# A change to a kernel

A Trainium2 kernel in raw Bass. Each change is traced through the code before it is run; then its result is given, and at the end why.

## The inputs

From the reference program:

~~~python
kernel_name = 'mk_gnn_resnorm_d4_gnn_r64_0a89d3'
~~~

The reference program's inputs, by name, type and shape:

~~~text
x: float32 [100000, 48]
src: int32 [25000]
dst: int32 [25000]
edge_attr_40: float32 [25000, 40]
edge_attr_48: float32 [25000, 48]
edge_weight: float32 [25000]
node_type_119: int32 [100000]
node_vec: float32 [100000]
L0_gnn_eps: float32 [1]
L1_gnn_W: float32 [48, 48]
L1_gnn_b: float32 [48]
L2_gnn_W: float32 [48, 48]
L2_gnn_b: float32 [48]
L3_gnn_W1: float32 [48, 40]
L3_gnn_b1: float32 [48]
L3_gnn_W2: float32 [48, 48]
L3_gnn_b2: float32 [48]
L3_gnn_emb: float32 [119, 32]
L3_gnn_adaptW: float32 [32, 32]
L3_gnn_gamma: float32 [48]
L3_gnn_beta: float32 [48]
~~~

## The kernel

This version passes the check below. Parts that the changes do not touch are left out, as marked.

~~~python
from contextlib import ExitStack, contextmanager
import concourse.bass as bass
from concourse import mybir
P = 128
D = 48
N = 100000
CN = 784
NP = P * CN
E = 25000
CE = 196
EP = P * CE
R = 28
H = 14
NBLK = CE // R
DBLK = CN // R
PER = DBLK // NBLK
XW = 52
RW = 98
A_DIM = 40
Z = 120
G = 32
EPS = 1e-5
# ... lines 23 to 31 left out
    def __init__(self, sem, step=1):
        self.sem, self.step, self.n, self.turn = sem, step, 0, 0
    def add(self):
        self.n += self.step
        return self.step
    def up(self, times=1):
        self.n += self.step * times
        return self.now()
    def now(self):
        return self.turn + self.n
def sort_turns():
    now, turns = 0, []
# ... lines 44 to 49 left out
        now = (now + min(m, 8)) % 2
    return turns, now
@contextmanager
def loop(eng, times, per):
    with eng.Fori(0, times) as i:
        before = {c: c.n for c in per}
        for c, k in per.items():
            c.turn = i * (k * c.step)
        yield i
        for c, k in per.items():
            assert c.n - before[c] == k * c.step, (c.sem, c.n - before[c], k * c.step)
            c.turn = 0
    for c, k in per.items():
        c.n = before[c] + times * k * c.step
def bass_gnn(nc, A, OUT):
    ALU, ACT, X = mybir.AluOpType, mybir.ActivationFunctionType, mybir.AxisListType.X
    ctx = ExitStack()
    with ctx:
        def sb(name, shape, dt=F32):
            return ctx.enter_context(nc.sbuf_tensor(name, shape, dt))
        def ps(name):
            return ctx.enter_context(nc.psum_tensor(name, [P, 512], F32))
# ... lines 72 to 76 left out
        X1 = dram("x1_table", [NP, D])
        Y1 = dram("y1_table", [NP, D])
# ... lines 79 to 83 left out
        def blk(table, k, w=D):
            return table.rearrange("(p c) d -> p c d", p=P)[:, bass.ds(k * R, R), 0:w]
        MG = sb("MG", [P, 1 + CE, D])
        M = MG[:, 1:1 + CE, :]
        XS = sb("XS", [P, CE, D])
        GX = sb("GX", [P, CE, D + 2])
        ring = sb("ring", [P, 2, H, RW])
        idx = sb("idx", [P, 2, H], I32)
        stage = sb("stage", [P, 2, H, D])
        din = sb("din", [P, 2, R * XW])
        du = sb("du", [P, 2, R, D])
        sq = sb("sq", [P, 2, R, D])
        do = sb("do", [P, 2, R, D])
        su = sb("su", [P, R, D])
# ... lines 98 to 103 stand in the diff
        dstI = sb("dstI", [P, CE], I32)
        dstS = sb("dstS", [P, CE], I32)
        key = sb("key", [P, CE])
        keyn = sb("keyn", [P, CE])
        cont = sb("cont", [P, CE])
# ... lines 109 to 121 left out
        ident = sb("ident", [P, P])
        identb = sb("identb", [P, P], BF16)
# ... lines 124 to 126 left out
        w1b = sb("w1b", [97, 96])
# ... lines 128 to 130 left out
        wm2 = sb("wm2", [D + 1, D])
        embw = sb("embw", [Z, G])
        embT = sb("embT", [G, Z])
        adT = sb("adT", [G, G])
        eaw = sb("eaw", [Z, G])
        rows = sb("rows", [P, 3, D])
        c2e = sb("c2e", [P, 1])
        lneps = sb("lneps", [P, 1])
        psgn = sb("psgn", [P, 8])
        pos = sb("pos", [P, SORT_C], I32)
        va = sb("va", [P, SORT_C])
        vb = sb("vb", [P, SORT_C])
# ... lines 143 to 153 stand in the diff
            "p (c z) -> p c z", z=Z)
        zbs = du[:, :, :, :].rearrange("p h c d -> p (h c d)")[:, 1700:1700 + CE // 2].bitcast(BF16)
        zbd = du[:, :, :, :].rearrange("p h c d -> p (h c d)")[:, 1800:1800 + CE // 2].bitcast(BF16)
        ea = din[:, 0, 0:R * A_DIM].rearrange("p (c a) -> p c a", a=A_DIM)
# ... lines 158 to 167 stand in the diff
        cib = sb("cib", [P, R])
# ... lines 169 to 176 stand in the diff
            "hot", "counted", "deg_done", "col_ready", "xa_ld0", "xa_ld1", "xa_done",
            "ld0", "ld1", "in_free", "out_ready", "st0", "st1", "short_done",
            "centered", "squared", "var_ready", "std_ready",
# ... lines 180 to 186 left out
        def views(*names):
            return [Count(S[n], 16 if n in FROM_DMA else 1) for n in names]
        block = ctx.enter_context(nc.Block())
        @block.sync
        def _(sp):
            consts, edges, ea48 = views("consts", "edges", "ea48")
            for to, of in ((srcI[:, :], A["src"][1:EP + 1]), (dstI[:, :], A["dst"][1:EP + 1]),
                           (t0[:, :].bitcast(I32), A["dst"][2:EP + 2]), (cnt[:, :].bitcast(I32), A["dst"][0:EP]),
                           (ew, A["ew"])):
                sp.dma_start(to, of.rearrange("(p c) -> p c", p=P)).then_inc(edges.sem, edges.add())
            sp.dma_start(vb[0:SORT_P, :].bitcast(I32), A["src"][1:EP + 1].rearrange("(p c) -> p c", p=SORT_P)).then_inc(edges.sem, edges.add())
# ... lines 198 to 205 left out
            ld, st = views("ld0", "ld1"), views("st0", "st1")
# ... lines 207 to 209 left out
                sp.dma_start(din[:, h, :], blk(A["xaux"], k, XW).rearrange("p c d -> p (c d)")).then_inc(xld[h].sem, xld[h].add())
# ... lines 211 to 215 left out
            with loop(sp, DBLK // 2 - 1, {xld[0]: 1, xld[1]: 1, st[0]: 1, st[1]: 1, col_ready: 2}) as i:
                for h in range(2):
                    xa_store(h, 2 * i + h)
                for h in range(2):
                    sp.wait_ge(st[h].sem, st[h].now())
# ... lines 221 to 223 left out
            for h in range(2):
                sp.wait_ge(st[h].sem, st[h].now())
            sp.sem_inc(S["xa_done"], 1)
            in_free, out_ready = views("in_free", "out_ready")
            def load(h, k, table, w):
                sp.wait_ge(in_free.sem, in_free.up())
                sp.dma_start(din[:, h, 0:R * w], blk(table, k, w).rearrange("p c d -> p (c d)")).then_inc(ld[h].sem, ld[h].add())
            def store(h, k, tables):
                sp.wait_ge(out_ready.sem, out_ready.up())
                for buf, table in tables:
                    sp.dma_start(blk(table, k), buf[:, h, :, :]).then_inc(st[h].sem, st[h].add())
            def dense(table, w, tables, before=None):
                if before:
                    before()
                for h in range(2):
                    load(h, h, table, w)
# ... lines 240 to 254 stand in the diff
                sp.wait_ge(mfree.sem, mfree.up())
                sp.dma_start(ea, A["ea40"].rearrange("(p c) a -> p c a", p=P)[:, bass.ds(i * R, R), :]).then_inc(mld.sem, mld.add())
            rec_ready, rec_st = views("rec_ready", "rec_st")
# ... lines 258 to 261 left out
            sp.dma_start(recv[:, :, 0:D], M).then_inc(rec_st.sem, rec_st.add())
# ... lines 263 to 276 left out
        def _(pool):
            own, = views("pool")
            fill, sc = views("fill0", "fill1"), views("sc0", "sc1")
            ring_free, rows_ready = views("ring_free", "rows_ready")
# ... lines 281 to 306 left out
                        pool.sem_inc(S["stage_free"], 1)
# ... lines 308 to 314 left out
                pool.sem_inc(S["stage_free"], 1)
# ... lines 316 to 336 left out
        def _(act):
            own, = views("act")
            fill = views("fill0", "fill1")
            centered, var_ready, xs_free, rows_new, stage_free, scanned = views(
                "centered", "var_ready", "xs_free", "rows_new", "stage_free", "scanned")
            trans, ask = views("trans", "ask_act")
            act.wait_ge(S["init"], 1)
            act.wait_ge(S["consts"], 16 * 18)
            act.sem_inc(S["ring_free"], 2)
            act.sem_inc(S["stage_free"], 2)
            def take(h, uses, also=None):
                act.wait_ge(fill[h].sem, fill[h].up(H))
                for to, of in uses:
                    nc.scalar.activation(to, of, ACT.Copy).then_inc(own.sem, own.add())
                act.wait_ge(own.sem, own.now())
                if also:
# ... lines 353 to 368 stand in the diff
                                         ).then_inc(S["hT_ready"], 1)
            def to_stage(of, i):
                act.wait_ge(rows_new.sem, rows_new.up())
                for h in range(2):
                    act.wait_ge(stage_free.sem, stage_free.up())
                    nc.scalar.activation(stage[:, h, :, :], of[:, bass.ds((2 * i + h) * H, H), :], ACT.Copy
                                         ).then_inc(S["rows_ready"], 1)
            def function(of, what=ACT.Sqrt):
                act.wait_ge(ask.sem, ask.up())
                nc.scalar.activation(of, of, what).then_inc(S["act_done"], 1)
            pair = [(0, du[:, 0, :, :]), (1, du[:, 1, :, :])]
# ... lines 380 to 385 left out
            with loop(act, NBLK, {own: 8, fill[0]: H, fill[1]: H, xs_free: 2, centered: PER + 1,
                                  var_ready: PER + 1, ask: 1}) as i:
                act.wait_ge(xs_free.sem, xs_free.up(2))
                for h in range(2):
                    cols = bass.ds((2 * i + h) * H, H)
                    take(h, [(XS[:, cols, :], ring[:, h, :, 0:D]),
                             (nv[:, cols], ring[:, h, :, D]),
# ... lines 393 to 422 stand in the diff
                evacuate()
                norm(pair[:1])
# ... lines 425 to 427 left out
            with loop(act, NBLK, {own: 2, fill[0]: H, fill[1]: H, centered: PER, var_ready: PER}) as i:
                for h in range(2):
                    cols = bass.ds((2 * i + h) * H, H)
# ... lines 431 to 450 stand in the diff
                norm([(0, su[:, :, :])])
                to_stage(XS, i)
        @block.tensor
        def _(pe):
            T = nc.tensor
            hot, ask, h_ready, hT_ready, mm_used = views("hot", "ask_pe", "h_ready", "hT_ready", "mm_used")
            ld = views("ld0", "ld1")
            pe.wait_ge(S["consts"], 16 * 18)
            pe.wait_ge(S["init"], 1)
            def flip():
                pe.wait_ge(ask.sem, ask.up())
                T.transpose(psG[0:D + 1, 0:P], tail[:, :], ident[:, :]).then_inc(S["pe_done"], 1)
# ... lines 463 to 485 stand in the diff
                    last = T.matmul((psA, psB)[c][:, 0:CN // 2], ohp[:, g, :],
# ... lines 487 to 544 stand in the diff
            for n in sort_turns()[0]:
                pe.wait_ge(ask.sem, ask.up())
                for h in range(2):
                    last = T.transpose(psT[0][:, h * P:(h + 1) * P], (vb, va)[n][:, h * P:(h + 1) * P], ident[:, :])
                last.then_inc(S["pe_done"], 1)
# ... lines 550 to 556 left out
        def _(dve):
            V = nc.vector
            own, = views("dve")
            def one(instruction):
                instruction.then_inc(own.sem, own.add())
                dve.wait_ge(own.sem, own.now())
            def along(t, w=D):
                return t.unsqueeze(2).broadcast_to([P, t.shape[1], w])
            def down(t, n=R):
                return t.unsqueeze(1).broadcast_to([P, n, t.shape[1]])
# ... lines 567 to 572 stand in the diff
                dve.wait_ge(act_done.sem, act_done.up())
            def ask_pe():
                dve.sem_inc(S["ask_pe"], 1)
                dve.wait_ge(pe_done.sem, pe_done.up())
            V.memset(hT[:, :, :], 1.0).then_inc(own.sem, own.add())
            V.memset(lneps[:, :], EPS).then_inc(own.sem, own.add())
            V.memset(zero1[:, :], 0.0).then_inc(own.sem, own.add())
            V.memset(MG[:, 0:1, :], 0.0).then_inc(own.sem, own.add())
            dve.wait_ge(S["consts"], 16 * 18)
# ... lines 582 to 588 stand in the diff
            def flipped(to, column):
# ... lines 590 to 616 left out
            one(V.tensor_scalar(tmpf, colf, 0.0, None, ALU.is_lt))
            V.tensor_tensor(parf, parf, tmpf, ALU.subtract).then_inc(own.sem, own.add())
            one(V.scalar_tensor_tensor(colf, tmpf, float(CN), colf, ALU.mult, ALU.add))
# ... lines 620 to 633 stand in the diff
                cols = bass.ds(c * H, H)
                for f in range(D):
                    V.tensor_tensor_scan(M[:, cols, f], cont[:, cols], of(f), MG[:, bass.ds(c * H, 1), f],
                                            ALU.mult, ALU.add).then_inc(own.sem, own.add())
                dve.wait_ge(own.sem, own.now())
            dve.wait_ge(S["ea48"], 16)
            with loop(dve, DBLK // 2, {own: 2 + D, xld[0]: 1, xld[1]: 1, kept: 1, st[0]: 1, st[1]: 1}) as i:
                for h in range(2):
                    dve.wait_ge(xld[h].sem, xld[h].up())
                    V.tensor_copy(din[:, h, :].rearrange("p (c w) -> p c w", w=XW)[:, :, D + 3],
                                  deg[:, bass.ds((2 * i + h) * R, R)]).then_inc(S["col_ready"], 1)
                    st[h].n += 16
                dve.wait_ge(kept.sem, kept.up())
# ... lines 647 to 656 left out
            def carries(with_counts):
                V.memset(shT[:, 0:1], 0.0).then_inc(own.sem, own.add())
                V.tensor_copy(tail[:, 0:D], M[:, CE - 1, :]).then_inc(own.sem, own.add())
# ... lines 660 to 666 left out
                    one(V.scalar_tensor_tensor(cnt[:, :], pre[:, :], carry[:, D:D + 1], cnt[:, :], ALU.mult, ALU.add))
# ... lines 668 to 674 stand in the diff
                for h, x, u, out in units:
                    V.scalar_tensor_tensor(u, along(mu[:, h, :]), -1.0 / D, x, ALU.mult, ALU.add
# ... lines 677 to 689 stand in the diff
            DO = [do[:, h, :, :] for h in range(2)]
            pair = [(h, DU[h], DU[h], DO[h]) for h in range(2)]
            def wide(h, w):
                return din[:, h, 0:R * w].rearrange("p (c w) -> p c w", w=w)[:, :, 0:D]
# ... lines 694 to 712 stand in the diff
                cols = bass.ds(i * R, R)
# ... lines 714 to 716 left out
                V.reciprocal(cib[:, :], cib[:, :]).then_inc(own.sem, own.add())
# ... lines 718 to 720 left out
                dve.sem_inc(S["rows_new"], 1)
            def taken(h, x):
                for g in range(4):
# ... lines 724 to 743 stand in the diff
            V.tensor_copy(zbs, zs[:, :]).then_inc(own.sem, own.add())
            V.tensor_copy(zbd, zd[:, :]).then_inc(own.sem, own.add())
            V.memset(h1T, 1.0).then_inc(own.sem, own.add())
# ... lines 747 to 749 left out
            ask_act()
# ... lines 751 to 778 stand in the diff
            dve.sem_inc(S["rec_ready"], 1)
# ... lines 780 to 784 left out
            ask_act()
            one(V.reciprocal(t1[:, :], t1[:, :]))
# ... lines 787 to 798 stand in the diff
            one(V.tensor_tensor(M, XS[:, :, :], along(end[:, :]), ALU.mult))
            one(V.tensor_scalar(t0[:, :], end[:, :], -1.0, 1.0, ALU.mult, ALU.add))
            for f in range(D):
                V.tensor_tensor_scan(M[:, ::-1, f], t0[:, ::-1], M[:, ::-1, f], 0.0, ALU.mult, ALU.add).then_inc(own.sem, own.add())
# ... lines 803 to 870 left out
            one(V.tensor_copy(srcI[:, :], key[:, :]))
# ... lines 872 to 913 stand in the diff
            ask_act()
            one(V.reciprocal(t0[:, :], t0[:, :]))
# ... lines 916 to 929 stand in the diff
            one(V.tensor_scalar(t0[:, :], cnt[:, :], 1e-8, None, ALU.max))
            one(V.reciprocal(t0[:, :], t0[:, :]))
            with loop(dve, NBLK, {own: 2 + 2 + 3 + 2 * NORM1, squared: 2, std_ready: 2}) as i:
# ... lines 933 to 941 left out
                dve.sem_inc(S["rows_new"], 1)
def kernel(**inputs):
# ... lines 944 to 962 left out
    xaux = np.zeros((NP, XW), f32)
# ... lines 964 to 970 left out
        now = (place >> (m - 8)) & 1 if m < 15 else 0
        psgn[:, m - 8] = (1 - 2 * now) * (1 - 2 * ((place >> (m - 9)) & 1))
    arrays = {
# ... lines 974 to 977 left out
        "iota": np.tile(np.arange(CN, dtype=np.int16), (P, 1)),
# ... lines 979 to 996 left out
~~~

## The check

Each version is built for the chip and then run in the instruction-level simulator with its race detector on. The run must end, and the outputs must be finite and agree with the reference within bounds. A version can fail by a data race, a semaphore race, a deadlock, NaN or inf, wrong values, a read of memory that it has not written, or a refusal by the build. The simulator fills memory that was never written with NaN and refuses most reads of bytes that still belong to an earlier tile.

## Change 1, to the kernel above

~~~diff
--- before.py
+++ after.py
@@ -98,6 +98,8 @@
         hT = sb("hT", [97, 2, 512])
         mu = sb("mu", [P, 2, R])
         var = sb("var", [P, 2, R])
+        std = sb("std", [P, 2, R])
+        c2s = sb("c2s", [P, 1])
         srs = sb("srs", [P, 2, R])
         deg = sb("deg", [P, CN])
         srcI = sb("srcI", [P, CE], I32)
@@ -143,11 +145,12 @@
         zero1 = sb("zero1", [P, 1])
         gflat = GX[:, :, :].rearrange("p c w -> p (c w)")
         iota = gflat[:, 0:CN // 2].bitcast(I16)
-        ohc = gflat[:, 400:400 + CN].bitcast(BF16).rearrange("p (h c) -> p h c", h=2)
-        ohp = gflat[:, 1200:1200 + P].bitcast(BF16).rearrange("p (h c) -> p h c", h=2)
-        colf = gflat[:, 1400:1400 + CE]
-        parf = gflat[:, 1600:1600 + CE]
-        tmpf = gflat[:, 1800:1800 + CE]
+        ohc = gflat[:, 400:400 + 2 * CN].bitcast(BF16).rearrange("p (h c) -> p h c", h=4)
+        ohp = gflat[:, 2000:2000 + 2 * P].bitcast(BF16).rearrange("p (h c) -> p h c", h=4)
+        colf = gflat[:, 2300:2300 + CE]
+        parf = gflat[:, 2500:2500 + CE]
+        tmpf = gflat[:, 2700:2700 + CE]
+        dy = gflat[:, 3000:3000 + 2 * R * D].rearrange("p (h c d) -> p h c d", h=2, d=D)
         ohs = du[:, :, :, :].rearrange("p h c d -> p (h c d)")[:, 0:R * Z // 2].bitcast(BF16).rearrange(
             "p (c z) -> p c z", z=Z)
         ohd = sq[:, :, :, :].rearrange("p h c d -> p (h c d)")[:, 0:R * Z // 2].bitcast(BF16).rearrange(
@@ -158,10 +161,9 @@
         doflat = do[:, :, :, :].rearrange("p h c d -> p (h c d)")
         eaT = doflat[0:A_DIM, 0:512]
         h1T = doflat[0:D + 1, 512:1024]
-        zT = doflat[0:Z, 1024:1536]
-        zT2 = doflat[0:Z, 1536:2048]
-        ejs = doflat[:, 2048:2048 + 4 * G].rearrange("p (c g) -> p c g", g=G)
-        prod = doflat[:, 2200:2200 + 4 * G].rearrange("p (c g) -> p c g", g=G)
+        zT = doflat[0:Z, 1024:2048]
+        ejs = [doflat[:, 2048 + 128 * k:2048 + 128 * k + 4 * G].rearrange("p (c g) -> p c g", g=G) for k in range(2)]
+        prod = sq[:, 1, R - 4:R, 0:G]
         gsum = doflat[:, 2400:2400 + 4 * D].rearrange("p (c d) -> p c d", d=D)
         lg = sb("lg", [P, 4])
         iotaz = sb("iotaz", [P, Z], BF16)
@@ -169,8 +171,8 @@
         restT = sb("restT", [D + 1, P])
         ew = t1[:, :]
         psT = [ps("psT0"), ps("psT1")]
-        psO = [ps("psO0"), ps("psO1")]
         psA, psB, psC, psG = ps("psA"), ps("psB"), ps("psC"), ps("psG")
+        psO = [ps("psO0"), ps("psO1"), psA, psB]
         S = {n: sem(n) for n in (
             "dve", "act", "pool",
             "consts", "edges", "ea48", "init", "pool_turns", "pe_turns",
@@ -240,15 +242,15 @@
                 with loop(sp, DBLK // 2 - 1, {ld[0]: 1, ld[1]: 1, in_free: 2, out_ready: 2,
                                               st[0]: len(tables), st[1]: len(tables)}) as i:
                     for h in range(2):
+                        load(h, 2 * i + 2 + h, table, w)
+                    for h in range(2):
                         store(h, 2 * i + h, tables)
-                    for h in range(2):
-                        load(h, 2 * i + 2 + h, table, w)
                 for h in range(2):
                     store(h, DBLK - 2 + h, tables)
                 for h in range(2):
                     sp.wait_ge(st[h].sem, st[h].now())
                 sp.sem_inc(S["short_done"], 1)
-            dense(A["xaux"], XW, [(do, X1), (du, Y1)])
+            dense(A["xaux"], XW, [(do, X1), (dy, Y1)])
             dense(X1, D, [(do, X2)])
             mld, mfree = views("mlp_ld", "mlp_free")
             with loop(sp, NBLK, {mld: 1, mfree: 1}) as i:
@@ -353,16 +355,20 @@
                     act.wait_ge(also.sem, also.up())
                 act.sem_inc(S["ring_free"], 1)
                 act.sem_inc(S["kept"], 1)
-            def norm(units):
+            def squares(units):
                 for h, u in units:
                     act.wait_ge(centered.sem, centered.up())
                     nc.scalar.activation(sq[:, h, :, :], u, ACT.Square).then_inc(S["squared"], 1)
+            def roots(units, scale=1.0 / D):
                 for h, u in units:
                     act.wait_ge(var_ready.sem, var_ready.up())
-                    nc.scalar.activation(var[:, h, :], var[:, h, :], ACT.Sqrt, bias=lneps[:, 0:1],
-                                         scale=1.0 / D).then_inc(S["std_ready"], 1)
-            def evacuate():
-                for g in range(4):
+                    nc.scalar.activation(std[:, h, :], var[:, h, :], ACT.Sqrt, bias=lneps[:, 0:1],
+                                         scale=scale).then_inc(S["std_ready"], 1)
+            def norm(units, scale=1.0 / D):
+                squares(units)
+                roots(units, scale)
+            def evacuate(groups=range(4)):
+                for g in groups:
                     w = 256 if g == 3 else 512
                     act.wait_ge(trans.sem, trans.up())
                     nc.scalar.activation(hT[0:96, g % 2, 0:w], psT[g % 2][0:96, 0:w], ACT.Copy
@@ -393,30 +399,41 @@
                              (zd[:, cols], ring[:, h, :, D + 1].bitcast(I32)),
                              (dg[:, cols], ring[:, h, :, D + 3])])
                 for _ in range(PER // 2):
-                    norm(pair)
+                    norm(pair, c2s[:, 0:1])
                 function(cib[:, :])
                 norm([(0, su[:, :, :])])
-            with loop(act, NBLK, {stage_free: 2, rows_new: 1, centered: PER, var_ready: PER, trans: 4 * PER}) as i:
+            def short1(i, last=False):
                 to_stage(M, i)
-                for _ in range(PER // 2):
+                for q in range(PER // 2):
+                    ahead = not (last and q == PER // 2 - 1)
                     evacuate()
-                    evacuate()
-                    norm(pair)
+                    squares(pair)
+                    if ahead:
+                        evacuate((0, 1))
+                    roots(pair)
+                    if ahead:
+                        evacuate((2, 3))
+            evacuate()
+            with loop(act, NBLK - 1, {stage_free: 2, rows_new: 1, centered: PER, var_ready: PER, trans: 4 * PER}) as i:
+                short1(i)
+            short1(NBLK - 1, True)
             function(t1[:, :], ACT.Sin)
             mt, mo = views("mlp_t", "mlp_o")
-            with loop(act, NBLK, {mt: 4 * R // 4, mo: R // 4}) as i:
-                for g in range(R // 4):
+            with loop(act, NBLK, {mt: 3 * R // 4, mo: R // 4}) as i:
+                def operands():
+                    act.wait_ge(mt.sem, mt.up())
+                    nc.scalar.activation(zT, psO[0][0:Z, :].bitcast(BF16), ACT.Copy).then_inc(S["mlp_a"], 1)
                     act.wait_ge(mt.sem, mt.up())
                     nc.scalar.activation(eaT, psT[0][0:A_DIM, :], ACT.Copy).then_inc(S["mlp_a"], 1)
-                    act.wait_ge(mt.sem, mt.up())
-                    nc.scalar.activation(zT, psO[0][0:Z, 0:256].bitcast(BF16), ACT.Copy).then_inc(S["mlp_a"], 1)
-                    act.wait_ge(mt.sem, mt.up())
-                    nc.scalar.activation(zT2, psO[1][0:Z, 0:256].bitcast(BF16), ACT.Copy).then_inc(S["mlp_a"], 1)
+                operands()
+                for g in range(R // 4):
+                    act.wait_ge(mo.sem, mo.up())
+                    nc.scalar.activation(ejs[g % 2], (psB, psC)[g % 2][:, 4 * G:8 * G].rearrange("p (c g) -> p c g", g=G),
+                                         ACT.Copy).then_inc(S["mlp_a"], 1)
                     act.wait_ge(mt.sem, mt.up())
                     nc.scalar.activation(h1T[0:D, :], psA[0:D, :], ACT.Silu, bias=bm1[:, 0:1]).then_inc(S["mlp_a"], 1)
-                    act.wait_ge(mo.sem, mo.up())
-                    nc.scalar.activation(ejs, psC[:, 0:4 * G].rearrange("p (c g) -> p c g", g=G), ACT.Copy
-                                         ).then_inc(S["mlp_a"], 1)
+                    if g + 1 < R // 4:
+                        operands()
             function(t0[:, :])
             function(t1[:, :])
             with loop(act, NBLK, {stage_free: 2, rows_new: 1, centered: 1, var_ready: 1, trans: 4}) as i:
@@ -431,20 +448,19 @@
                     take(h, [(XS[:, cols, :], ring[:, h, :, 0:D])])
                 for _ in range(PER // 2):
                     norm(pair)
-            with loop(act, NBLK, {own: 4, scanned: 2, fill[0]: H, fill[1]: H, centered: 4, var_ready: 4}) as i:
+            function(deg[:, :])
+            with loop(act, NBLK, {own: 4, scanned: 2, fill[0]: H, fill[1]: H, centered: 2, var_ready: 2}) as i:
                 for h in range(2):
                     cols = bass.ds((2 * i + h) * H, H)
                     take(h, [(GX[:, cols, 0:D + 1], ring[:, h, :, D:RW - 1]),
                              (dstS[:, cols], ring[:, h, :, RW - 1].bitcast(I32))], scanned)
-                norm(pair)
                 norm(pair)
             function(t0[:, :])
             with loop(act, NBLK, {stage_free: 2, rows_new: 1, centered: 1, var_ready: 1, trans: 4}) as i:
                 evacuate()
                 norm(pair[:1])
                 to_stage(XS, i)
-            with loop(act, NBLK, {centered: 4, var_ready: 4}) as i:
-                norm(pair)
+            with loop(act, NBLK, {centered: 2, var_ready: 2}) as i:
                 norm(pair)
             with loop(act, NBLK, {stage_free: 2, rows_new: 1, centered: 2, var_ready: 2}) as i:
                 norm([(0, su[:, :, :])])
@@ -463,23 +479,32 @@
             def flip_back(at):
                 pe.wait_ge(ask.sem, ask.up())
                 T.transpose(psG[:, P:P + D + 1], shT[:, at:at + P], ident[0:D + 1, 0:D + 1]).then_inc(S["pe_done"], 1)
-            def product(rows_of, weights):
-                for g in range(4):
-                    n = 2 if g == 3 else 4
-                    for j in range(n):
+            def product(blocks, weights):
+                def turn(k):
+                    rows_of, h = blocks[k // 4]
+                    g = k % 4
+                    if g == 0 and h is not None:
+                        pe.wait_ge(ld[h].sem, ld[h].up())
+                    for j in range(2 if g == 3 else 4):
                         last = T.transpose(psT[g % 2][0:96, j * P:(j + 1) * P],
                                            rows_of[:, (4 * g + j) * 96:(4 * g + j + 1) * 96], ident[:, :])
                     last.then_inc(S["trans"], 1)
+                turn(0)
+                turn(1)
+                for k in range(4 * len(blocks)):
+                    g = k % 4
                     pe.wait_ge(hT_ready.sem, hT_ready.up())
                     pe.wait_ge(mm_used.sem, mm_used.up())
-                    for j in range(n):
-                        last = T.matmul(psO[g % 2][:, j * 96:(j + 1) * 96], hT[0:97, g % 2, j * P:(j + 1) * P],
+                    for j in range(2 if g == 3 else 4):
+                        last = T.matmul(psO[g][:, j * 96:(j + 1) * 96], hT[0:97, g % 2, j * P:(j + 1) * P],
                                         weights[:, :], start=True, stop=True)
                     last.then_inc(S["mm"], 1)
+                    if k + 2 < 4 * len(blocks):
+                        turn(k + 2)
             T.matmul(psG[0:Z, 0:G], embT[:, :], adT[:, :], start=True, stop=True).then_inc(S["pe_done"], 1)
             flip()
             flip()
-            pe.sem_inc(S["counted"], 2)
+            pe.sem_inc(S["counted"], 4)
             def count_edges(g, start, stop):
                 pe.wait_ge(hot.sem, hot.up())
                 for c in range(2):
@@ -487,58 +512,61 @@
                                     ohc[:, g, c * (CN // 2):(c + 1) * (CN // 2)],
                                     start=start, stop=stop, skip_group_check=True)
                 last.then_inc(S["counted"], 1)
-            count_edges(0, True, False)
-            count_edges(1, False, False)
-            with loop(pe, CE // 2 - 2, {hot: 2}) as i:
-                count_edges(0, False, False)
-                count_edges(1, False, False)
-            count_edges(0, False, False)
-            count_edges(1, False, True)
+            for g in range(4):
+                count_edges(g, g == 0, False)
+            with loop(pe, CE // 4 - 2, {hot: 4}) as i:
+                for g in range(4):
+                    count_edges(g, False, False)
+            for g in range(4):
+                count_edges(g, False, g == 3)
             flip()
             flip_back(0)
             for h in range(2):
                 ld[h].n = 16 * DBLK // 2
             with loop(pe, NBLK, {ld[0]: PER // 2, ld[1]: PER // 2, hT_ready: 4 * PER, mm_used: 4 * PER}) as i:
                 for _ in range(PER // 2):
-                    for h in range(2):
-                        pe.wait_ge(ld[h].sem, ld[h].up())
-                        product(din[:, h, :], w1b)
+                    product([(din[:, h, :], h) for h in range(2)], w1b)
             hots, mld, ma, mused = views("hots", "mlp_ld", "mlp_a", "mlp_used")
-            with loop(pe, NBLK, {hots: 1, mld: 1, ma: 5 * R // 4, mused: R // 4}) as i:
+            with loop(pe, NBLK, {hots: 1, mld: 1, ma: 4 * R // 4, mused: R // 4}) as i:
+                def operands(g):
+                    for k, oh in enumerate((ohs, ohd)):
+                        for j in range(4):
+                            last = T.transpose(psO[0][0:Z, :].bitcast(BF16)[:, (4 * k + j) * P:(4 * k + j + 1) * P],
+                                               oh[:, 4 * g + j, :], identb[:, :])
+                    last.then_inc(S["mlp_t"], 1)
+                    for j in range(4):
+                        last = T.transpose(psT[0][0:A_DIM, j * P:(j + 1) * P], ea[:, 4 * g + j, :], ident[:, :])
+                    last.then_inc(S["mlp_t"], 1)
                 pe.wait_ge(hots.sem, hots.up())
                 pe.wait_ge(mld.sem, mld.up())
                 pe.sem_inc(S["pe_turns"], 1)
+                operands(0)
                 for g in range(R // 4):
+                    bank = (psB, psC)[g % 2]
+                    pe.wait_ge(ma.sem, ma.up())
+                    pe.wait_ge(mused.sem, mused.up())
                     for j in range(4):
-                        last = T.transpose(psT[0][0:A_DIM, j * P:(j + 1) * P], ea[:, 4 * g + j, :], ident[:, :])
-                    last.then_inc(S["mlp_t"], 1)
-                    for oh, bank in ((ohs, psO[0]), (ohd, psO[1])):
-                        for j in range(4):
-                            last = T.transpose(bank[0:Z, 0:256].bitcast(BF16)[:, j * P:(j + 1) * P],
-                                               oh[:, 4 * g + j, :], identb[:, :])
-                        last.then_inc(S["mlp_t"], 1)
+                        T.matmul(bank[:, j * G:(j + 1) * G], zT[:, j * P:(j + 1) * P], embw[:, :], start=True, stop=True)
+                        last = T.matmul(bank[:, (4 + j) * G:(5 + j) * G], zT[:, (4 + j) * P:(5 + j) * P], eaw[:, :],
+                                        start=True, stop=True)
+                    last.then_inc(S["mlp_o"], 1)
                     pe.wait_ge(ma.sem, ma.up())
                     pe.sem_inc(S["pe_turns"], 1)
                     T.matmul(psA[0:D, :], wm1[:, :], eaT, start=True, stop=True).then_inc(S["mlp_t"], 1)
-                    pe.wait_ge(ma.sem, ma.up(2))
-                    pe.wait_ge(mused.sem, mused.up())
-                    for j in range(4):
-                        T.matmul(psB[:, j * G:(j + 1) * G], zT[:, j * P:(j + 1) * P], embw[:, :], start=True, stop=True)
-                        last = T.matmul(psC[:, j * G:(j + 1) * G], zT2[:, j * P:(j + 1) * P], eaw[:, :],
-                                        start=True, stop=True)
-                    last.then_inc(S["mlp_o"], 1)
+                    if g + 1 < R // 4:
+                        operands(g + 1)
                     pe.wait_ge(ma.sem, ma.up(2))
                     for j in range(4):
-                        last = T.matmul(psG[:, j * D:(j + 1) * D], h1T[:, j * P:(j + 1) * P], wm2[:, :],
-                                        start=True, stop=True)
+                        last = T.matmul(psG[:, (g % 2) * 256 + j * D:(g % 2) * 256 + (j + 1) * D],
+                                        h1T[:, j * P:(j + 1) * P], wm2[:, :], start=True, stop=True)
                     last.then_inc(S["mlp_g"], 1)
             flip()
             flip_back(0)
-            suf_rows = su[:, :, :].rearrange("p c d -> p (c d)")
+            su_rows = su[:, :, :].rearrange("p c d -> p (c d)")
             def products(weights):
                 with loop(pe, NBLK, {h_ready: 1, hT_ready: 4, mm_used: 4}) as i:
                     pe.wait_ge(h_ready.sem, h_ready.up())
-                    product(suf_rows, weights)
+                    product([(su_rows, None)], weights)
             products(w1b)
             flip()
             flip_back(1)
@@ -567,6 +595,7 @@
             act_done, pe_done = views("act_done", "pe_done")
             ld, st, xld = views("ld0", "ld1"), views("st0", "st1"), views("xa_ld0", "xa_ld1")
             squared, std_ready, kept, mm, counted = views("squared", "std_ready", "kept", "mm", "counted")
+            mm_used, = views("mm_used")
             fill = views("fill0", "fill1")
             def ask_act():
                 dve.sem_inc(S["ask_act"], 1)
@@ -582,7 +611,7 @@
             one(V.tensor_scalar(c2e[:, :], c2e[:, :], 2.0, None, ALU.add))
             one(V.tensor_scalar(rows[:, 0, :], rows[:, 0, :], 0.0, None, ALU.max))
             dve.sem_inc(S["init"], 1)
-            dve.sem_inc(S["mm_used"], 2)
+            dve.sem_inc(mm_used.sem, mm_used.up(4))
             dve.sem_inc(S["in_free"], 2)
             dve.wait_ge(pe_done.sem, pe_done.up())
             one(V.tensor_copy(eaw[:, :], psG[0:Z, 0:G]))
@@ -620,14 +649,14 @@
             one(V.tensor_scalar(tmpf, colf, float(CN), None, ALU.is_ge))
             V.tensor_tensor(parf, parf, tmpf, ALU.add).then_inc(own.sem, own.add())
             one(V.scalar_tensor_tensor(colf, tmpf, -float(CN), colf, ALU.mult, ALU.add))
-            with loop(dve, CE // H, {counted: H}) as i:
-                for t in range(H):
-                    g = t % 2
+            with loop(dve, CE // R, {counted: R}) as i:
+                for t in range(R):
+                    g = t % 4
                     dve.wait_ge(counted.sem, counted.up())
-                    V.tensor_scalar(ohp[:, g, :], iota[:, 0:P], parf[:, bass.ds(i * H + t, 1)], None, ALU.is_equal)
-                    V.tensor_scalar(ohc[:, g, :], iota[:, :], colf[:, bass.ds(i * H + t, 1)], None, ALU.is_equal
+                    V.tensor_scalar(ohp[:, g, :], iota[:, 0:P], parf[:, bass.ds(i * R + t, 1)], None, ALU.is_equal)
+                    V.tensor_scalar(ohc[:, g, :], iota[:, :], colf[:, bass.ds(i * R + t, 1)], None, ALU.is_equal
                                     ).then_inc(S["hot"], 1)
-            dve.wait_ge(counted.sem, counted.up(2))
+            dve.wait_ge(counted.sem, counted.up(4))
             V.tensor_copy(deg[:, 0:CN // 2], psA[:, 0:CN // 2]).then_inc(own.sem, own.add())
             one(V.tensor_copy(deg[:, CN // 2:CN], psB[:, 0:CN // 2]))
             def scans(c, of):
@@ -668,7 +697,7 @@
             def carried(cols, mask=pre, n=R):
                 one(V.tensor_tensor(su[:, :, :], along(mask[:, cols]), down(carry[:, 0:D]), ALU.mult))
                 one(V.tensor_tensor(M[:, cols, :], M[:, cols, :], su[:, :, :], ALU.add))
-            def norm(units):
+            def norm(units, factor=None, free=False, stores=False, keep=None):
                 for h, x, u, out in units:
                     V.tensor_reduce(mu[:, h, :], x, X, ALU.add).then_inc(own.sem, own.add())
                 dve.wait_ge(own.sem, own.now())
@@ -677,13 +706,23 @@
                                            ).then_inc(S["centered"], 1)
                 for h, x, u, out in units:
                     dve.wait_ge(squared.sem, squared.up())
+                    if free:
+                        dve.sem_inc(S["in_free"], 1)
                     V.tensor_reduce(var[:, h, :], sq[:, h, :, :], X, ALU.add).then_inc(S["var_ready"], 1)
                 for h, x, u, out in units:
                     dve.wait_ge(std_ready.sem, std_ready.up())
-                    V.reciprocal(srs[:, h, :], var[:, h, :]).then_inc(own.sem, own.add())
+                    V.reciprocal(srs[:, h, :], std[:, h, :]).then_inc(own.sem, own.add())
+                    if keep:
+                        V.tensor_copy(keep(h), var[:, h, :]).then_inc(own.sem, own.add())
                 dve.wait_ge(own.sem, own.now())
                 for h, x, u, out in units:
-                    V.tensor_tensor(out, u, along(srs[:, h, :]), ALU.mult).then_inc(own.sem, own.add())
+                    if stores:
+                        dve.wait_ge(st[h].sem, st[h].now())
+                    if factor is None:
+                        V.tensor_tensor(out, u, along(srs[:, h, :]), ALU.mult).then_inc(own.sem, own.add())
+                    else:
+                        V.scalar_tensor_tensor(out, u, factor, along(srs[:, h, :]), ALU.mult, ALU.mult
+                                               ).then_inc(own.sem, own.add())
                 dve.wait_ge(own.sem, own.now())
             NORM1, NORM2 = 3, 6
             DU = [du[:, h, :, :] for h in range(2)]
@@ -694,19 +733,16 @@
             one(V.memset(t0[:, :], 1.0))
             counts(t0[:, :])
             carries(True)
-            per = {own: 2 * (2 + NORM2) + 6 + NORM1, ld[0]: 2, ld[1]: 2, st[0]: 4, st[1]: 4, kept: 2,
+            one(V.scalar_tensor_tensor(c2s[:, :], c2e[:, :], 1.0 / D, c2e[:, :], ALU.mult, ALU.mult))
+            per = {own: 2 * NORM2 + 6 + NORM1, ld[0]: 2, ld[1]: 2, st[0]: 4, st[1]: 4, kept: 2,
                    squared: PER + 1, std_ready: PER + 1, act_done: 1}
             with loop(dve, NBLK, per) as i:
                 for q in range(PER // 2):
                     for h in range(2):
                         dve.wait_ge(ld[h].sem, ld[h].up())
-                        dve.wait_ge(st[h].sem, st[h].now())
-                        V.tensor_scalar(DU[h], wide(h, XW), c2e[:, 0:1], None, ALU.mult).then_inc(own.sem, own.add())
-                    dve.wait_ge(own.sem, own.now())
-                    dve.sem_inc(S["in_free"], 2)
-                    norm(pair)
+                    norm([(h, wide(h, XW), DU[h], DO[h]) for h in range(2)], factor=c2e[:, 0:1], free=True, stores=True)
                     for h in range(2):
-                        V.tensor_tensor(DU[h], DO[h], along(deg[:, bass.ds((PER * i + 2 * q + h) * R, R)]), ALU.mult
+                        V.tensor_tensor(dy[:, h, :, :], DO[h], along(deg[:, bass.ds((PER * i + 2 * q + h) * R, R)]), ALU.mult
                                         ).then_inc(S["out_ready"], 1)
                         st[h].n += 32
                 dve.wait_ge(kept.sem, kept.up(2))
@@ -724,20 +760,19 @@
                     n = 4 if g == 3 else 8
                     dve.wait_ge(mm.sem, mm.up())
                     V.scalar_tensor_tensor(DU[h][:, 8 * g:8 * g + n, :],
-                                              psO[g % 2][:, 0:n * D].rearrange("p (c d) -> p c d", d=D), 0.0,
-                                              x(g, n), ALU.max, ALU.add).then_inc(own.sem, own.add())
-                    dve.wait_ge(own.sem, own.now())
-                    dve.sem_inc(S["mm_used"], 1)
-            with loop(dve, NBLK, {own: 2 * (8 + NORM2), mm: 16, ld[0]: 2, ld[1]: 2, st[0]: 2, st[1]: 2,
+                                           psO[g][:, 0:n * D].rearrange("p (c d) -> p c d", d=D), 0.0,
+                                           x(g, n), ALU.max, ALU.add).then_inc(mm_used.sem, mm_used.add())
+            with loop(dve, NBLK, {own: 2 * NORM2, mm: 16, mm_used: 16, ld[0]: 2, ld[1]: 2, st[0]: 2, st[1]: 2,
                                   squared: PER, std_ready: PER}) as i:
                 for q in range(PER // 2):
                     for h in range(2):
                         dve.wait_ge(ld[h].sem, ld[h].up())
                         taken(h, lambda g, n: wide(h, D)[:, 8 * g:8 * g + n, :])
-                        dve.wait_ge(st[h].sem, st[h].now())
+                    dve.wait_ge(mm_used.sem, mm_used.now())
+                    dve.sem_inc(S["in_free"], 2)
+                    norm(pair, stores=True)
+                    for h in range(2):
                         st[h].n += 16
-                    dve.sem_inc(S["in_free"], 2)
-                    norm(pair)
                     dve.sem_inc(S["out_ready"], 2)
             for h in range(2):
                 dve.wait_ge(st[h].sem, st[h].now())
@@ -751,28 +786,39 @@
             one(V.scalar_tensor_tensor(t1[:, :], t1[:, :], 1.0, t0[:, :], ALU.add, ALU.mult))
             one(V.tensor_tensor(t1[:, :], t1[:, :], nv[:, :], ALU.mult))
             dve.sem_inc(S["mlp_free"], 1)
-            dve.sem_inc(S["mlp_used"], 1)
+            dve.sem_inc(S["mlp_used"], 2)
             for h in range(2):
                 fill[h].n = 2 * CE // 2 * 16
             ma, mg = views("mlp_a", "mlp_g")
-            with loop(dve, NBLK, {own: 2 * D + 2 + 4 * R // 4, ma: 5 * R // 4, mg: R // 4, fill[0]: H, fill[1]: H}) as i:
-                for h in range(2):
-                    dve.wait_ge(fill[h].sem, fill[h].up(H))
-                    scans(2 * i + h, lambda f: ring[:, h, :, f])
-                    dve.sem_inc(S["ring_free"], 1)
+            steps = [(h, f) for h in range(2) for f in range(D)]
+            with loop(dve, NBLK, {own: 2 * D + 2 + 4 * R // 4, ma: 4 * R // 4, mg: R // 4, fill[0]: H, fill[1]: H}) as i:
                 cols = bass.ds(i * R, R)
                 V.tensor_tensor(ohs, down(iotaz[:, :]), along(zbs[:, cols], Z), ALU.is_equal).then_inc(own.sem, own.add())
                 one(V.tensor_tensor(ohd, down(iotaz[:, :]), along(zbd[:, cols], Z), ALU.is_equal))
                 dve.sem_inc(S["hots"], 1)
                 for g in range(R // 4):
+                    for h, f in steps[14 * g:14 * g + 14]:
+                        half = bass.ds((2 * i + h) * H, H)
+                        if f == 0:
+                            dve.wait_ge(own.sem, own.now())
+                            dve.wait_ge(fill[h].sem, fill[h].up(H))
+                        V.tensor_tensor_scan(M[:, half, f], cont[:, half], ring[:, h, :, f],
+                                             MG[:, bass.ds((2 * i + h) * H, 1), f], ALU.mult, ALU.add
+                                             ).then_inc(own.sem, own.add())
+                        if f == D - 1:
+                            dve.wait_ge(own.sem, own.now())
+                            dve.sem_inc(S["ring_free"], 1)
                     c4 = bass.ds(i * R + 4 * g, 4)
-                    dve.wait_ge(ma.sem, ma.up(5))
-                    one(V.tensor_tensor(prod, psB[:, 0:4 * G].rearrange("p (c g) -> p c g", g=G), ejs, ALU.mult))
+                    dve.wait_ge(ma.sem, ma.up(3 if g == 0 else 4))
+                    one(V.tensor_tensor(prod, (psB, psC)[g % 2][:, 0:4 * G].rearrange("p (c g) -> p c g", g=G),
+                                        ejs[g % 2], ALU.mult))
                     one(V.tensor_reduce(lg[:, :], prod, X, ALU.add))
                     dve.wait_ge(mg.sem, mg.up())
-                    one(V.tensor_tensor(gsum, psG[:, 0:4 * D].rearrange("p (c d) -> p c d", d=D), along(lg[:, :]), ALU.add))
+                    one(V.tensor_tensor(gsum, psG[:, (g % 2) * 256:(g % 2) * 256 + 4 * D].rearrange(
+                        "p (c d) -> p c d", d=D), along(lg[:, :]), ALU.add))
                     dve.sem_inc(S["mlp_used"], 1)
                     one(V.tensor_tensor(GX[:, c4, 0:D], gsum, along(t1[:, c4]), ALU.mult))
+                ma.n += 1
                 dve.sem_inc(S["mlp_free"], 1)
             V.tensor_copy(GX[:, :, D], nv[:, :]).then_inc(own.sem, own.add())
             one(V.tensor_copy(GX[:, :, D + 1].bitcast(I32), dstI[:, :]))
@@ -787,12 +833,13 @@
             one(V.tensor_scalar(dg[:, :], dg[:, :], 1.0, None, ALU.min))
             one(V.tensor_tensor(t1[:, :], t1[:, :], dg[:, :], ALU.mult))
             def update_by_product():
-                with loop(dve, NBLK, {own: 2 + 1 + 4 + NORM1, mm: 4, squared: 1, std_ready: 1}) as i:
+                with loop(dve, NBLK, {own: 2 + 1 + NORM1, mm: 4, mm_used: 4, squared: 1, std_ready: 1}) as i:
                     cols = bass.ds(i * R, R)
                     carried(cols)
                     one(V.tensor_tensor(su[:, :, :], M[:, cols, :], along(t0[:, cols]), ALU.mult))
                     dve.sem_inc(S["h_ready"], 1)
                     taken(0, lambda g, n: XS[:, bass.ds(i * R + 8 * g, n), :])
+                    dve.wait_ge(mm_used.sem, mm_used.now())
                     norm([(0, DU[0], DU[0], XS[:, cols, :])])
                     dve.sem_inc(S["rows_new"], 1)
             update_by_product()
@@ -872,42 +919,51 @@
             writers(key[:, :])
             one(V.memset(t0[:, :], 1.0))
             counts(t0[:, :])
-            with loop(dve, NBLK, {own: 2 * (2 + NORM2), ld[0]: 2, ld[1]: 2, st[0]: 4, st[1]: 4,
+            with loop(dve, NBLK, {own: 2 * (4 + NORM2), ld[0]: 2, ld[1]: 2, st[0]: 4, st[1]: 4,
                                   squared: PER, std_ready: PER}) as i:
                 for q in range(PER // 2):
                     for h in range(2):
                         dve.wait_ge(ld[h].sem, ld[h].up())
-                        dve.wait_ge(st[h].sem, st[h].now())
                         V.tensor_tensor(DU[h], wide(h, D), down(rows[:, 0, :]), ALU.add).then_inc(own.sem, own.add())
-                        st[h].n += 32
                     dve.wait_ge(own.sem, own.now())
                     dve.sem_inc(S["in_free"], 2)
-                    norm(pair)
+                    norm(pair, stores=True, keep=lambda h: deg[:, bass.ds((PER * i + 2 * q + h) * R, R)])
+                    for h in range(2):
+                        st[h].n += 32
                     dve.sem_inc(S["out_ready"], 2)
-            def short3():
+            mid = DU[0].rearrange("p c d -> p (c d)")[:, 0:CN]
+            one(V.tensor_scalar(mid, deg[:, :], D * EPS, None, ALU.add))
+            one(V.reciprocal(mid, mid))
+            one(V.tensor_tensor(deg[:, :], deg[:, :], mid, ALU.mult))
+            one(V.tensor_scalar(deg[:, :], deg[:, :], EPS, None, ALU.add))
+            ask_act()
+            one(V.reciprocal(deg[:, :], deg[:, :]))
+            def short3(i):
                 for h in range(2):
                     dve.wait_ge(ld[h].sem, ld[h].up())
-                norm([(h, wide(h, D), DU[h], DU[h]) for h in range(2)])
-                for what, of in ((ALU.mult, lambda h: down(rows[:, 1, :])), (ALU.add, lambda h: down(rows[:, 2, :])),
-                                 (ALU.add, lambda h: wide(h, D))):
-                    for h in range(2):
-                        V.tensor_tensor(DU[h], DU[h], of(h), what).then_inc(own.sem, own.add())
-                    dve.wait_ge(own.sem, own.now())
+                    V.tensor_tensor(DU[h], along(deg[:, bass.ds((2 * i + h) * R, R)]), down(rows[:, 1, :]), ALU.mult
+                                    ).then_inc(own.sem, own.add())
+                dve.wait_ge(own.sem, own.now())
+                for h in range(2):
+                    V.scalar_tensor_tensor(DU[h], DU[h], 1.0, wide(h, D), ALU.add, ALU.mult).then_inc(own.sem, own.add())
+                dve.wait_ge(own.sem, own.now())
                 dve.sem_inc(S["in_free"], 2)
                 for h in range(2):
-                    dve.wait_ge(st[h].sem, st[h].now())
+                    V.tensor_tensor(DU[h], DU[h], down(rows[:, 2, :]), ALU.add).then_inc(own.sem, own.add())
+                dve.wait_ge(own.sem, own.now())
+                norm(pair, stores=True)
+                for h in range(2):
                     st[h].n += 16
-                norm(pair)
                 dve.sem_inc(S["out_ready"], 2)
             for h in range(2):
                 fill[h].n = 4 * CE // 2 * 16
-            short = {ld[0]: 1, ld[1]: 1, st[0]: 1, st[1]: 1, squared: 4, std_ready: 4}
-            with loop(dve, NBLK, {own: 2 * D + 2 * NORM2 + 6, fill[0]: H, fill[1]: H, **short}) as i:
+            short = {ld[0]: 1, ld[1]: 1, st[0]: 1, st[1]: 1, squared: 2, std_ready: 2}
+            with loop(dve, NBLK, {own: 2 * D + NORM2 + 6, fill[0]: H, fill[1]: H, **short}) as i:
                 for h in range(2):
                     dve.wait_ge(fill[h].sem, fill[h].up(H))
                     scans(2 * i + h, lambda f: ring[:, h, :, f])
                     dve.sem_inc(S["scanned"], 1)
-                short3()
+                short3(i)
             dve.wait_ge(kept.sem, kept.up(2 * CE // H))
             carries(True)
             one(V.tensor_copy(t0[:, :], cnt[:, :]))
@@ -916,14 +972,14 @@
             update_by_product()
             for h in range(2):
                 assert fill[h].n == 5 * CE // 2 * 16
-            with loop(dve, NBLK, {own: 2 + 2 * D + 2 * NORM2 + 6, fill[0]: H, fill[1]: H, **short}) as i:
+            with loop(dve, NBLK, {own: 2 + 2 * D + NORM2 + 6, fill[0]: H, fill[1]: H, **short}) as i:
                 for h in range(2):
                     dve.wait_ge(fill[h].sem, fill[h].up(H))
                     cols = bass.ds((2 * i + h) * H, H)
                     one(V.tensor_tensor(M[:, cols, :], ring[:, h, :, 0:D], GX[:, cols, 0:D], ALU.mult))
                     dve.sem_inc(S["ring_free"], 1)
                     scans(2 * i + h, lambda f: M[:, cols, f])
-                short3()
+                short3(i + NBLK)
             one(V.tensor_copy(nv[:, :], GX[:, :, D]))
             counts(nv[:, :])
             carries(True)
~~~

### Trace

1. Hunks in order.
- New SBUF tensors `std`, `c2s`.
- GX aliases: `ohc`, `ohp` get four slots; new `dy` at 3000.
- `zT` widens to 1024; `ejs` doubles; `prod` moves into `sq`.
- `psO` becomes psO0, psO1, psA, psB.
- `dense`: loads before stores; Y1 is stored from `dy`.
- ACT: `norm` splits into `squares` and `roots`; `short1` evacuates ahead; MLP reordered; `function(deg)`; one `norm` fewer in two loops.
- PE: `product` runs two turns ahead; four count slots; MLP pipelined over psB/psC and halves of psG.
- DVE: `mm_used` becomes a view, 4 tokens; `norm` gains options; `taken` increments `mm_used`; scans interleaved; `mlp_used` 2; `short3` rewritten on `deg`.

2. Aliases. `ohc` 400..1968, `ohp` 2000..2256, `tmpf` ends 2896, `dy` 3000..5688 of 9800. `ejs[1]` is 2176..2304, below `gsum` at 2400. `ohd` covers `sq` words 0..1680; `prod` starts at 1344+24·48=2496. All are disjoint. `dy` is stored in the first `dense` only, and the `st` waits before the MLP precede the GX writes.

3. Counting. `counted` starts at 4; edge t waits t+1, which frees slot t%4. PE: 4+47·4+4=196; DVE: 7·28=196; final wait 200=4+196. Balanced.

4. `dense` with loads first. Trip 0 loads wait `in_free` 3, 4, given in the first `norm` before its `st` wait at `st[h].now()`, which counts earlier stores only. `free=True` follows `squared` h, which follows the centring read of `din` h. No cycle. `out_ready` rides on the `dy` write, after `do` completed under `own`; that write follows the `stores` wait.

5. Arithmetic of the first norm. var·c²/D+eps under Sqrt, and out = u·c/std, equal the norm of c·x. `c2s` is written under `one` before `var_ready`; `(c2e·1/D)·c2e` is [P,1] throughout.

6. `product`. `turn(k+2)` overwrites `psT[g%2]` after the `hT_ready` wait for k. ACT's evacuation k+2 overwrites `hT` slot g%2, read by matmul k: it waits `trans` k+2, carried by a transpose issued after matmul k. The Trainium skill, "TensorE: Matmul & The Clock Gate", states matmuls start and end in program order. `mm_used`: matmul k waits k+1; tokens 4 plus one per finished `taken`, so `psO[g]` is free. ACT total: 4+14·8−4=112=7·16. In `short1`, `evacuate((2,3))` needs matmul 0 and 1 of the next pair, which need only finished `taken`s; the next load needs `in_free`, given before `norm`. No deadlock. DVE `mm_used.now()` is 4+8 after the first pair, matching its increments.

7. MLP counts. ACT order of `mlp_a`: zT0=1, eaT0=2, ejs0=3, h1T0=4, zT1=5, eaT1=6, ejs1=7, up to ejs6=27, h1T6=28. PE waits 1, 2, 4, then 5, 6, 8: right. DVE waits 3, 7, …, 27, then `ma.n += 1`: 28. `mt` 21, `mo` 7. Totals agree.

8. `operands(g+1)` on PE overwrites psO[0] and psT[0] after waits 1 and 2, so ACT's copies are done. ACT's zT(g+1) write waits `mlp_t` from transposes issued after the embedding matmuls g. psA: wm1 g+1 follows wait 6, past h1T0. h1T(g+1) follows wm2 g by PE order. `ejs[g%2]` rewrite needs `mo` g, behind `mused` g+1, i.e. DVE's gsum of g−2. In psB/psC, ACT's read finishes before DVE's wait on 3+4g passes. These close.

9. psG. PE writes `psG[:, (g % 2) * 256 + j * D: ...]`; DVE reads `psG[:, (g % 2) * 256:(g % 2) * 256 + 4 * D]`. `ps` allocates [P, 512] F32, 2 KiB: both halves lie in one bank, on all 128 partitions. Is the write for g=1 ordered against the read for g=0?
- DVE read g=0: waits `mg` 1, reads columns 0..192, then raises `mlp_used` to 3.
- PE at g=1 waits `mused` 2, met by `dve.sem_inc(S["mlp_used"], 2)` at the start. Its other waits are `ma` 5, 6, 8.
- `ma` 7 (ejs1) needs `mo` 2 from PE; `ma` 8 (h1T1) needs `mt` from PE. Neither passes through DVE.
- So wm2 g=1 writes columns 256..448 with no path from or to DVE's read at g=0, which sits behind 14 scans, `prod` and `lg`.
The old code, with one token, made PE wait for that read. Now the pair recurs for every g, 7·7 groups. The Trainium skill, "PSUM — Partial Sum Buffer", states that a TensorE write and a VectorE read on one bank and quadrant collide even at disjoint columns. This is an unordered bank conflict.

10. Trip boundary. g=6 uses psB and psG half 0; the next trip's g=0 uses the same. PE waits `hots`, raised by DVE after finishing all of g=6, so this closes. `ohs`/`ohd` rewrite follows `mg` of g=6, after all transposes. `mlp_free` likewise covers `ea`.

11. Scans. `steps` has 96 entries; 7·14=98 covers them. h=1, f=0 (index 48) waits `own`, so the carry column from h=0 is complete. `own` per trip: 96+2+28, as declared.

12. `short3`. Let s=Σu² kept in `deg`. The normed row has variance s/(s+D·eps) and mean 0; the code forms that, adds EPS, takes Sqrt and reciprocal. x·(1+r·g)+b equals the old expression. `keep` reads `var`, no longer overwritten by Sqrt; `own` 2·(2+2+6) matches `2 * (4 + NORM2)`. `mid` aliases DU[0] after the last norm's `own` wait. Which tables that `dense` stores is in lines left out. `short3(i + NBLK)` reaches block 27, inside CN. ACT's `function(deg)` sits at the matching place in ask order.

13. Weighing. Counts balance and no deadlock or unwritten read appears. The one fault on the printed lines is step 9: PE's write to one half of psG and DVE's read of the other half, same bank, unordered from the first MLP trip on every schedule. The bytes differ, so it depends on a bank-level report. The forecast is a data race by PSUM bank conflict.

Verdict before the run: it fails with a data race (chance of passing: 30 in 100).

### Result

The version failed with a data race.

~~~text
PsumBankConflict: PSUM bank conflict (core 0): PE WRITE(psG) and the earlier DVE READ(psG) both use PSUM bank 5, partitions 0-31, and nothing orders them: the earlier instruction is DVE instruction #1691 and engine PE is only synchronized with DVE instructions through #1674.
Prior Instruction I-5087 : DVE TensorTensor wait:S[mlp_g]>=R[DVE_tmp_5084] out=[dt.float32@do_set+2400:[[2688, 128], [1, 192]]] in=[dt.float32@psG_set:[[512, 128], [1, 192]], dt.float32@lg_set:[[4, 128], [1, 4], [0, 48]]] op=AluOpType.add  update:S[dve]++1
Current Instruction I-2858 :  PE Matmult wait:S[mlp_a]>=R[PE_tmp_2855] out=[dt.float32@psG_set+256:[[512, 128], [1, 48]]] in=[dt.float32@wm2_set:[[48, 49], [1, 48]], dt.float32@do_set+512:[[2688, 49], [1, 128]]] start_tensor_calc=True stop_tensor_calc=True tile_size=(64, 128) tile_position=(0, 0) 
~~~

## Trying a fix

Step 9 found this fault. The message's DVE TensorTensor is the `gsum` read at `do_set+2400`; the PE Matmult writes `psG_set+256`, the other half. Both use bank 5, and PE is synchronized only through DVE #1674, short of #1691. A repair needs two banks for two `mlp_used` tokens.

~~~diff
--- before.py
+++ after.py
@@ -558,5 +558,5 @@
                     pe.wait_ge(ma.sem, ma.up(2))
                     for j in range(4):
-                        last = T.matmul(psG[:, (g % 2) * 256 + j * D:(g % 2) * 256 + (j + 1) * D],
+                        last = T.matmul((psG, psO[1])[g % 2][:, j * D:(j + 1) * D],
                                         h1T[:, j * P:(j + 1) * P], wm2[:, :], start=True, stop=True)
                     last.then_inc(S["mlp_g"], 1)
@@ -815,5 +815,5 @@
                     one(V.tensor_reduce(lg[:, :], prod, X, ALU.add))
                     dve.wait_ge(mg.sem, mg.up())
-                    one(V.tensor_tensor(gsum, psG[:, (g % 2) * 256:(g % 2) * 256 + 4 * D].rearrange(
+                    one(V.tensor_tensor(gsum, (psG, psO[1])[g % 2][:, 0:4 * D].rearrange(
                         "p (c d) -> p c d", d=D), along(lg[:, :]), ALU.add))
                     dve.sem_inc(S["mlp_used"], 1)
~~~

Odd groups now use `psO[1]`, which the printed MLP lines leave idle. Its earlier `taken` reads precede `hots`; later products wait `h_ready`. Within a trip, `mused` at g covers the `gsum` read of g-2, the last on that bank; `hots` covers group 6 before the next group 0. Counts and space stay unchanged. The remaining risk is a later fault that the stop hid, such as `du` being stored in the left-out third `dense`, or the rewritten `short3` values. Chance of passing: 82 in 100.

The patched version passed the check.

The pass confirms that no bank conflict is left between the `wm2` writes and the `gsum` reads in the simulator; the patched version was not run on a chip. It cures the fault: within a trip a group's write now meets only the read of two groups earlier, which its `mlp_used` wait covers, and across trips `hots` orders the read of group 6 before the next write of group 0 on psG. It adds no wait and gives up no overlap, only the idle `psO[1]`. Two banks go with keeping two `mlp_used` tokens; one token would also have ordered the pair on one bank, at the cost of that overlap. The risk in the third `dense` was a guess at left-out lines. No printed line shows another place to mend.

## Why change 1 failed

The rule comes from the Trainium skill, "PSUM — Partial Sum Buffer": two engines that use one bank and quadrant at the same time collide, even at disjoint columns. Before the change, the single initial `mlp_used` token made PE wait for the previous group's `gsum` read, so one bank was enough. A chip would be harmed whenever the two accesses overlap in time: `PSUM_COLLISION` and wrong data read (not run).

The trace in hindsight. Step 9 decided it, and its ordering argument holds. Its one false claim is "recurs for every g, 7·7 groups": step 10 orders g=6 against the next trip's g=0 through `hots`, so the unordered pairs of read g and write g+1 number 6 per trip, 42 in all. Step 13's doubt, "depends on a bank-level report", is settled: the simulator reports by bank and partitions. Step 12 rested on left-out lines for the tables stored and for the place of `function(deg)` in ask order; the patched version changes only the two `wm2` result lines, so the simulator raised nothing there. Step 6's "one per finished `taken`" is miscounted: `taken` raises `mm_used` once for each of its four groups, as that step's own 4+8 after a pair assumes.

To carry over. When a change adds a semaphore token so that PE runs a group ahead of a PSUM reader, check that the alternating slots lie in different banks (or quadrants), or that another wait still orders the two accesses; two column ranges of one [P, 512] fp32 tensor share a bank.
